# Earlier loading for the output projection, and shared expert weights pre-rounded through DRAM, with a new SBUF order for the attention and expert phases

A Trainium2 kernel in raw Bass for eight cores, reviewed for correctness before it was run.

## The reference

~~~python
import numpy as np
import jax
import jax.numpy as jnp
def _softmax(x, axis=-1):
    return jax.nn.softmax(x, axis=axis)
def _gelu(x):
    return jax.nn.gelu(x, approximate=True)
def _silu(x):
    return jax.nn.silu(x)
def _sigmoid(x):
    return jax.nn.sigmoid(x)
def _layernorm(x, axis=-1, eps=1e-5):
    m = jnp.mean(x, axis=axis, keepdims=True)
    v = jnp.var(x, axis=axis, keepdims=True)
    return (x - m) / jnp.sqrt(v + eps)
def _scatter_add(tgt, idx, src, axis=0):
    return tgt.at[idx].add(src)
def _segment_sum(src, seg, n):
    return jax.ops.segment_sum(src, seg, n)
kernel_name = 'mk_prb_d1_jaxref_1024_d5c7aa'
def setup_inputs(seed: int = 0):
    np.random.seed(seed)
    _w = jnp.asarray
    def _L0_attn_setup():
        import jax, jax.numpy as jnp
        import numpy as np
        B, S, D_IN, D_OUT, H = (4, 2048, 1024, 1024, 16)
        HD = D_OUT // H
        key = jax.random.key(seed)
        ks = jax.random.split(key, 6)
        s = 1.0 / np.sqrt(D_IN)
        return {'x': jax.random.normal(ks[0], (B, S, D_IN), dtype=jnp.float32), 'Wq': jax.random.uniform(ks[1], (D_IN, D_OUT), jnp.float32, -s, s), 'Wk': jax.random.uniform(ks[2], (D_IN, D_OUT), jnp.float32, -s, s), 'Wv': jax.random.uniform(ks[3], (D_IN, D_OUT), jnp.float32, -s, s), 'Wo': jax.random.uniform(ks[4], (D_OUT, D_OUT), jnp.float32, -s, s), 'bo': jax.random.uniform(ks[5], (D_OUT,), jnp.float32, -s, s)}
    _L0_attn_in = _L0_attn_setup()
    def _L0_ffn_setup():
        import jax, jax.numpy as jnp
        import numpy as np
        H = 1024
        I = 512
        E = 8
        K = 2
        SI = I * 2
        B, S = (2, 1024)
        def _mlp(x, gw, uw, dw):
            return jax.nn.silu(x @ gw.T) * (x @ uw.T) @ dw.T
        key = jax.random.key(seed)
        ks = jax.random.split(key, 9)
        s = 0.02
        return {'x': jax.random.normal(ks[0], (B, S, H), jnp.float32), 'gate_w': jax.random.normal(ks[1], (E, H), jnp.float32) * s, 'lb_bias': jnp.zeros((E,), jnp.float32), 'expert_gate_w': jax.random.normal(ks[2], (E, I, H), jnp.float32) * s, 'expert_up_w': jax.random.normal(ks[3], (E, I, H), jnp.float32) * s, 'expert_down_w': jax.random.normal(ks[4], (E, H, I), jnp.float32) * s, 'shared_gate_w': jax.random.normal(ks[5], (SI, H), jnp.float32) * s, 'shared_up_w': jax.random.normal(ks[6], (SI, H), jnp.float32) * s, 'shared_down_w': jax.random.normal(ks[7], (H, SI), jnp.float32) * s}
    _L0_ffn_in = _L0_ffn_setup()
    _d = {
        "L0_attn_x": _L0_attn_in["x"],
        "L0_attn_Wq": _L0_attn_in["Wq"],
        "L0_attn_Wk": _L0_attn_in["Wk"],
        "L0_attn_Wv": _L0_attn_in["Wv"],
        "L0_attn_Wo": _L0_attn_in["Wo"],
        "L0_attn_bo": _L0_attn_in["bo"],
        "L0_ffn_gate_w": _L0_ffn_in["gate_w"],
        "L0_ffn_lb_bias": _L0_ffn_in["lb_bias"],
        "L0_ffn_expert_gate_w": _L0_ffn_in["expert_gate_w"],
        "L0_ffn_expert_up_w": _L0_ffn_in["expert_up_w"],
        "L0_ffn_expert_down_w": _L0_ffn_in["expert_down_w"],
        "L0_ffn_shared_gate_w": _L0_ffn_in["shared_gate_w"],
        "L0_ffn_shared_up_w": _L0_ffn_in["shared_up_w"],
        "L0_ffn_shared_down_w": _L0_ffn_in["shared_down_w"],
    }
    _x0 = _d["L0_attn_x"]
    _d["L0_attn_x"] = jax.random.normal(jax.random.fold_in(jax.random.key(seed), 1), (2, 8192, 1024), dtype=_x0.dtype)
    del _x0
    return _d
def reference(L0_attn_x, L0_attn_Wq, L0_attn_Wk, L0_attn_Wv, L0_attn_Wo, L0_attn_bo, L0_ffn_gate_w, L0_ffn_lb_bias, L0_ffn_expert_gate_w, L0_ffn_expert_up_w, L0_ffn_expert_down_w, L0_ffn_shared_gate_w, L0_ffn_shared_up_w, L0_ffn_shared_down_w):
    def _L0_attn_ref(x, Wq, Wk, Wv, Wo, bo):
        import jax, jax.numpy as jnp
        import numpy as np
        B, S, D_IN, D_OUT, H = (4, 2048, 1024, 1024, 16)
        HD = D_OUT // H
        b, n, _ = x.shape
        q = (x @ Wq).reshape(b, n, H, HD).transpose(0, 2, 1, 3)
        k = (x @ Wk).reshape(b, n, H, HD).transpose(0, 2, 1, 3)
        v = (x @ Wv).reshape(b, n, H, HD).transpose(0, 2, 1, 3)
        scores = jnp.einsum('bhqd,bhkd->bhqk', q, k) / np.sqrt(HD).astype(np.float32)
        causal = jnp.tril(jnp.ones((n, n), dtype=bool))
        scores = jnp.where(causal, scores, -jnp.inf)
        attn = jax.nn.softmax(scores, axis=-1)
        ctx = jnp.einsum('bhqk,bhkd->bhqd', attn, v)
        ctx = ctx.transpose(0, 2, 1, 3).reshape(b, n, D_OUT)
        return ctx @ Wo + bo
    def _L0_ffn_ref(x, gate_w, lb_bias, expert_gate_w, expert_up_w, expert_down_w, shared_gate_w, shared_up_w, shared_down_w):
        import jax, jax.numpy as jnp
        import numpy as np
        H = 1024
        I = 512
        E = 8
        K = 2
        SI = I * 2
        B, S = (2, 1024)
        def _mlp(x, gw, uw, dw):
            return jax.nn.silu(x @ gw.T) * (x @ uw.T) @ dw.T
        b, s, h = x.shape
        xf = x.reshape(-1, h)
        logits = xf @ gate_w.T + lb_bias
        scores = jax.nn.sigmoid(logits.astype(jnp.float32))
        topw, topi = jax.lax.top_k(scores, K)
        topw = (topw / (topw.sum(-1, keepdims=True) + 1e-08)).astype(x.dtype)
        out = jnp.zeros_like(xf)
        for e in range(E):
            m = topi == e
            sel = m.any(axis=-1)
            cnt = m.sum()
            wmean = (topw * m).sum() / jnp.maximum(cnt, 1).astype(topw.dtype)
            y = _mlp(xf, expert_gate_w[e], expert_up_w[e], expert_down_w[e])
            out = out + jnp.where(sel[:, None], y * wmean, jnp.zeros((), x.dtype))
        out = out.reshape(b, s, h)
        out = out + _mlp(x, shared_gate_w, shared_up_w, shared_down_w)
        return out
    x = L0_attn_x
    xn = _layernorm(x, axis=-1)
    x = x + _L0_attn_ref(xn, L0_attn_Wq, L0_attn_Wk, L0_attn_Wv, L0_attn_Wo, L0_attn_bo) + _L0_ffn_ref(xn, L0_ffn_gate_w, L0_ffn_lb_bias, L0_ffn_expert_gate_w, L0_ffn_expert_up_w, L0_ffn_expert_down_w, L0_ffn_shared_gate_w, L0_ffn_shared_up_w, L0_ffn_shared_down_w)
    return x
~~~

## The kernel before

This version passed the check below.

Parts that the change does not touch are left out, as marked.

~~~python
import numpy as np
import concourse.bass as bass
import concourse.bacc as bacc
import concourse.mybir as mybir
from concourse.bass_utils import run_bass_kernel_spmd
from contextlib import ExitStack
F32 = mybir.dt.float32
BF16 = mybir.dt.bfloat16
I32 = mybir.dt.int32
U32 = mybir.dt.uint32
AF = mybir.ActivationFunctionType
ALU = mybir.AluOpType
AX = mybir.AxisListType
D = 1024
NH = 16
HD = 64
NE = 8
IE = 512
EXP_SHIFT = 2.0
LN_EPS = 1e-5
def units_of(g):
    units = [[(kt, 0, 0)] for kt in range(16 * g)]
# ... lines 23 to 37 left out
def build_nc(S=8192):
    T = S // 4
    PFX = S
    NKT = PFX // 128
    NQT = T // 128
    NQB = T // 512
    NCH = S // 512
    NCHO = T // 512
    NT = 2 * S // 128
    NBLK = (2 * T - NE) // 256 + NE
    WE = 24 * IE
    UNITS = [units_of(g) for g in range(NQB)]
    NU = [len(u) for u in UNITS]
    NUH = sum(NU)
    NGRP = 8 * NQB
    nc = bacc.Bacc("TRN2", target_bir_lowering=False,
                   dynamic_dma_scratch_size=16384)
    x_b = nc.dram_tensor("x_b", [NCH, 128, 8 * 512], F32, kind="ExternalInput")
    x_o = nc.dram_tensor("x_o", [NCH, 128, 8 * 512], F32, kind="ExternalInput")
    x_own = nc.dram_tensor("x_own", [T, D], F32, kind="ExternalInput")
    wq = nc.dram_tensor("wq", [128, 8 * D], F32, kind="ExternalInput")
    wk = nc.dram_tensor("wk", [128, 8 * D], F32, kind="ExternalInput")
    wv = nc.dram_tensor("wv", [128, 8 * D], F32, kind="ExternalInput")
    wo = nc.dram_tensor("wo", [128, 8 * D], F32, kind="ExternalInput")
    bo = nc.dram_tensor("bo", [1, D], F32, kind="ExternalInput")
    gwT = nc.dram_tensor("gwT", [128, 8 * NE], F32, kind="ExternalInput")
    lb = nc.dram_tensor("lb", [1, NE], F32, kind="ExternalInput")
    wexp = nc.dram_tensor("wexp", [NE, 128, WE], F32, kind="ExternalInput")
    sgwT = nc.dram_tensor("sgwT", [128, 8 * 2 * IE], F32, kind="ExternalInput")
    suwT = nc.dram_tensor("suwT", [128, 8 * 2 * IE], F32, kind="ExternalInput")
    sdwT = nc.dram_tensor("sdwT", [128, 8 * D], F32, kind="ExternalInput")
    msk = nc.dram_tensor("msk", [128, 32], F32, kind="ExternalInput")
    y = nc.dram_tensor("y", [T, D], F32, kind="ExternalOutput")
    k_spill = nc.dram_tensor("k_spill", [8, 128, PFX], BF16, kind="Internal")
    v_spill = nc.dram_tensor("v_spill", [8, 128, NKT * 128], BF16, kind="Internal")
    wgu_d = nc.dram_tensor("wgu_d", [NE * 128, 16 * IE], BF16, kind="Internal")
    wdn_d = nc.dram_tensor("wdn_d", [NE * 128, 8 * IE], BF16, kind="Internal")
    xs = nc.dram_tensor("xs", [NBLK * 256, D], BF16, kind="Internal")
    ys = nc.dram_tensor("ys", [NBLK * 256, D], F32, kind="Internal")
    xsT_d = nc.dram_tensor("xsT_d", [NBLK, 128, 8 * 256], BF16, kind="Internal")
    r_spill = nc.dram_tensor("r_spill", [T, D], F32, kind="Internal")
    es = ExitStack()
    def sb(st, name, shape, dtype):
        return st.enter_context(nc.sbuf_tensor(name, shape, dtype))
    def ps(st, name, shape, dtype=F32):
        return st.enter_context(nc.psum_tensor(name, shape, dtype))
    def sem(name):
        return es.enter_context(nc.semaphore(name))
    ones_mat = sb(es, "ones_mat", [128, 128], BF16)
    ones_col_f = sb(es, "ones_col_f", [128, 1], F32)
    ones_row_f = sb(es, "ones_row_f", [1, 128], F32)
    ones_blk = sb(es, "ones_blk", [128, 32], BF16)
    sel_f = sb(es, "sel_f", [128, 128], F32)
    msk_sb = sb(es, "msk_sb", [128, 32], BF16)
    ones_row_bf = sb(es, "ones_row_bf", [1, 128], BF16)
    eps_col = sb(es, "eps_col", [128, 1], F32)
    lb_sb = sb(es, "lb_sb", [1, NE], F32)
    m1o = sb(es, "m1o", [128, NQT * NE], BF16)
    m2o = sb(es, "m2o", [128, NQT * NE], BF16)
    rs_o = sb(es, "rs_o", [128, NQT], F32)
    nm_o = sb(es, "nm_o", [128, NQT], F32)
    idx1 = sb(es, "idx1", [128, NQT], U32)
    idx2 = sb(es, "idx2", [128, NQT], U32)
    widx = sb(es, "widx", [128, NBLK], U32)
    coef1 = sb(es, "coef1", [128, NQT], F32)
    coef2 = sb(es, "coef2", [128, NQT], F32)
    ctmp = sb(es, "ctmp", [128, NQT * NE], F32)
    sc_row = sb(es, "sc_row", [1, 16], F32)
    wmean_row = sb(es, "wmean_row", [1, NE], F32)
    xn_own = sb(es, "xn_own", [128, 8 * T], BF16)
    QW = 8 * T + 8 * D
# ... lines 109 to 147 left out
        same = sb(m, "same", [128, NBLK], F32)
        mmo = sb(m, "mmo", [128, NQT * NE], BF16)
        nb8 = sb(m, "nb8", [128, NE], F32)
        cum8 = sb(m, "cum8", [128, NE], F32)
        off8 = sb(m, "off8", [128, NE], F32)
        tnm = sb(m, "tnm", [128, NT], F32)
        tvar = sb(m, "tvar", [128, NT], F32)
        trs = sb(m, "trs", [128, NT], F32)
        tr1 = sb(m, "tr1", [128, NT], F32)
        tr2 = sb(m, "tr2", [128, NT], F32)
        wsum = sb(m, "wsum", [128, 16], F32)
        lgt = xc[0]
        sgt = xc[1]
        m1t = x2[0][:, 0:NT * NE]
        m2t = x2[1][:, 0:NT * NE]
        pos = nm_sb[:, 0:NQT * NE]
        tot = nm_sb[:, NQT * NE:2 * NQT * NE]
        pk = nm_sb[:, 2 * NQT * NE:2 * NQT * NE + 2 * NQT]
        rs_t = nm_sb[:, 288:288 + 4 * NQT]
        nm_t = nm_sb[:, 288 + 4 * NQT:288 + 8 * NQT]
        base = rs_sb[:, 0:(NQT + 1) * NE]
        psSt = ps(m, "psSt", [128, 512])
        psM1 = ps(m, "psM1", [128, 512])
        psM2 = ps(m, "psM2", [128, 512])
        psTt = ps(m, "psTt", [128, 512])
        psK = [ps(m, f"psK{i}", [128, 512]) for i in range(2)]
        psV = [ps(m, f"psV{i}", [128, 512]) for i in range(2)]
    cw = sb(es, "cw", [128, 8 * T + 8 * D], BF16)
    ctxT = cw[:, 0:8 * T]
    wo_sb = cw[:, 8 * T:8 * T + 8 * D]
    with ExitStack() as m:
        l_sb = sb(m, "l_sb", [128, 512], F32)
        rl_sb = sb(m, "rl_sb", [128, 512], F32)
        xf = [sb(m, f"xf{i}", [128, D], F32) for i in range(2)]
        kring, vring = [], []
        for i in range(2):
            kring.append(sb(m, f"kring{i}", [128, PFX], BF16))
            vring.append(sb(m, f"vring{i}", [128, PFX], BF16))
        xt = [wq_sb[:, (5 + i) * 1024:(6 + i) * 1024] for i in range(3)]
        xst = wq_sb[:, 5 * 1024:7 * 1024]
        pt = [wq_sb[:, i * 1024:(i + 1) * 1024] for i in range(5)]
        psO = [ps(m, f"psO{i}", [128, 512]) for i in range(2)]
        psL = [ps(m, f"psL{i}", [128, 512]) for i in range(2)]
        psS = [ps(m, f"psS{i}", [128, 1024]) for i in range(2)]
    with ExitStack() as m:
        wgu = [qw[:, i * 16 * IE:(i + 1) * 16 * IE] for i in range(2)]
        wdn = [qw[:, (32 + 8 * i) * IE:(40 + 8 * i) * IE] for i in range(2)]
        sgw = cw[:, 0:8 * 2 * IE]
        suw = cw[:, 8 * 2 * IE:16 * 2 * IE]
        sdw = cw[:, 16 * 2 * IE:16 * 2 * IE + 8 * D]
        xr = [sb(m, f"xr{i}", [128, D], F32) for i in range(3)]
        xsT = [sb(m, f"xsT{i}", [128, 8 * 256], BF16) for i in range(2)]
        sg_buf = [sb(m, f"sg{i}", [128, 512], BF16) for i in range(2)]
        h_sb = [sb(m, f"h{i}", [128, 4 * 256], BF16) for i in range(2)]
        ysb = [sb(m, f"ysb{i}", [128, D], F32) for i in range(4)]
        hs_sb = [sb(m, f"hs{i}", [128, 8 * 512], BF16) for i in range(2)]
        gat = [sb(m, f"gat{i}", [128, D], F32) for i in range(4)]
        bo_sb = sb(m, "bo_sb", [1, D], BF16)
        xr = xr + gat
        psGx = [ps(m, f"psGx{i}", [128, 512]) for i in range(2)]
        psUx = [ps(m, f"psUx{i}", [128, 512]) for i in range(2)]
        psD = [ps(m, f"psD{i}", [128, 512]) for i in range(2)]
        psY = psD
        psWM = ps(m, "psWM", [128, NE])
    s_const = sem("s_const")
    s_sel = sem("s_sel")
    s_gw = sem("s_gw")
    s_smallw = sem("s_smallw")
    s_cs = sem("s_cs")
    s_csb = sem("s_csb")
    s_x0 = [sem(f"s_x0{i}") for i in range(2)]
    s_xb = [sem(f"s_xb{i}") for i in range(2)]
    s_xr = [sem(f"s_xr{i}") for i in range(2)]
    s_sq = sem("s_sq")
    s_strip = sem("s_strip")
    s_st = sem("s_st")
    s_bc = sem("s_bc")
    s_tt = sem("s_tt")
    s_ttc = sem("s_ttc")
    s_var = sem("s_var")
    s_std = sem("s_std")
    s_nrm = sem("s_nrm")
    s_xn = sem("s_xn")
    s_own = sem("s_own")
    s_wk = sem("s_wk")
    s_wv = sem("s_wv")
    s_wq = sem("s_wq")
    s_kmm = sem("s_kmm")
    s_kev = sem("s_kev")
    s_kst = [sem(f"s_kst{i}") for i in range(2)]
    s_vmm = sem("s_vmm")
    s_vev = sem("s_vev")
    s_vst = [sem(f"s_vst{i}") for i in range(2)]
    s_rvar = sem("s_rvar")
    s_rstd = sem("s_rstd")
    s_lg = sem("s_lg")
    s_sig = sem("s_sig")
    s_rt = sem("s_rt")
    s_ws = sem("s_ws")
    s_sc = sem("s_sc")
    s_wmean = sem("s_wmean")
    s_mm = sem("s_mm")
    s_disp = sem("s_disp")
    s_mmo = sem("s_mmo")
    s_cum = sem("s_cum")
    s_cumc = sem("s_cumc")
    s_idx = sem("s_idx")
    s_xf = [sem(f"s_xf{i}") for i in range(2)]
    s_xt = sem("s_xt")
    s_scat = [sem(f"s_scat{i}") for i in range(3)]
    s_zero = sem("s_zero")
    s_xst = sem("s_xst")
    s_xsd = sem("s_xsd")
    s_wbf = sem("s_wbf")
    s_ring = [sem(f"s_ring{i}") for i in range(2)]
    s_smm = sem("s_smm")
    s_exp = sem("s_exp")
    s_msk = sem("s_msk")
    s_pav = sem("s_pav")
    s_grp = sem("s_grp")
    s_lc = sem("s_lc")
    s_lb = sem("s_lb")
    s_rl = sem("s_rl")
    s_ctx = sem("s_ctx")
    s_xl = [sem(f"s_xl{i}") for i in range(7)]
    s_xst3 = [sem(f"s_xst3{i}") for i in range(7)]
    s_wo = sem("s_wo")
    s_bo = sem("s_bo")
    s_o = sem("s_o")
    s_r = sem("s_r")
    s_wmb = sem("s_wmb")
    s_coef = sem("s_coef")
    s_wgu = [sem(f"s_wgu{i}") for i in range(2)]
    s_wdn = [sem(f"s_wdn{i}") for i in range(2)]
    s_xsT = [sem(f"s_xsT{i}") for i in range(2)]
    s_gu = sem("s_gu")
    s_silu = sem("s_silu")
    s_h = sem("s_h")
    s_d = sem("s_d")
    s_ya = sem("s_ya")
    s_yv = sem("s_yv")
    s_yst = [sem(f"s_yst{i}") for i in range(4)]
    s_shw = sem("s_shw")
    s_shd = sem("s_shd")
    s_gat = [sem(f"s_gat{i}") for i in range(2)]
    s_c1 = sem("s_c1")
    s_c2 = sem("s_c2")
    NEV = (NBLK + 1) // 2
# ... lines 296 to 300 left out
    def beside(b):
        at, of = max(b - 4, 0), NBLK - 4
        return pieces[len(pieces) * at // of:len(pieces) * (at + 1) // of] if b >= 4 else []
    def slot(k):
        return k % 7 if k < NQT else (k - NQT) % 3
# ... lines 306 to 326 left out
    def unit0(q):
        return (q // NQB) * NUH + sum(NU[:q % NQB])
    def masked0(q, u):
        return 9 * q + u - (NU[q % NQB] - 9)
    def pool_program(g):
# ... lines 332 to 335 left out
        def load_r(ci):
            g.dma_start(out=xoth[ci % 2],
                        in_=bass.AP(x_o, ci * 128 * 4096, [[4096, 128], [1, 4096]])
                        ).then_inc(s_xr[ci % 2], 16)
        def load_half(dst, src, half, signal):
            g.dma_start(out=dst[:, half * 4096:(half + 1) * 4096],
                        in_=bass.AP(src, half * 4096, [[8 * D, 128], [1, 4096]])
                        ).then_inc(signal, 16)
        g.dma_start(out=gw_sb[:, :], in_=gwT[:, :]).then_inc(s_gw, 16)
# ... lines 345 to 396 left out
            if ci + 2 < NCH:
                g.wait_ge(s_strip, at_of(2 * ci) + 1)
                load_x(ci + 2)
                g.wait_ge(s_strip, at_of(2 * ci + 1) + 1)
                load_r(ci + 2)
            else:
                g.wait_ge(s_strip, at_of(2 * ci + 1) + 1)
                load_half(wq_sb, wq, ci % 2, s_wq)
        g.wait_ge(s_vev, 8 * NCH)
        g.wait_ge(s_idx, 3)
        g.wait_ge(s_kst[0], 16 * NCH)
        g.wait_ge(s_kst[1], 16 * NCH)
        g.wait_ge(s_vst[0], 16 * NCH)
        g.wait_ge(s_vst[1], 16 * NCH)
        load_half(wo_sb, wo, 0, s_wo)
        load_half(wo_sb, wo, 1, s_wo)
        g.wait_ge(s_zero, 16 * (NCH - 1))
        def scatter(tt):
            g.wait_ge(s_xt, tt + 1)
            for idx in (idx1, idx2):
                g.indirect_dma_start(
                    out=xs[:, :], out_offset=bass.IndirectOffsetOnAxis(ap=idx[:, tt:tt + 1], axis=0),
                    in_=xt[tt % 3], in_offset=None).then_inc(s_scat[tt % 3], 16)
        def round_weights(half):
            row = half * 64
            g.dma_start(out=bass.AP(wgu_d, row * 16 * IE, [[16 * IE, 64], [2048, 4], [1, 2048]]),
                        in_=bass.AP(wexp, row * WE, [[WE, 64], [2048, 4], [1, 2048]])
                        ).then_inc(s_wbf, 16)
            g.dma_start(out=bass.AP(wdn_d, row * 8 * IE, [[8 * IE, 64], [2048, 2], [1, 2048]]),
                        in_=bass.AP(wexp, row * WE + 16 * IE, [[WE, 64], [2048, 2], [1, 2048]])
                        ).then_inc(s_wbf, 16)
        for q in range(NGRP):
            for u in range(NU[q % NQB] - 9, NU[q % NQB]):
                n = unit0(q) + u
                at = 8 * T + (n % 5) * 1024
                g.wait_ge(s_exp, n + 1)
                unit = UNITS[q % NQB][u]
                if len(unit) == 1:
                    own = bass.AP(qw, at, [[QW, 128], [512, 2], [1, 32]])
                    by = bass.AP(msk_sb, 0, [[32, 128], [0, 2], [1, 32]])
                else:
                    own = bass.AP(qw, at, [[QW, 128], [512, 2], [unit[1][2], 2], [1, 32]])
                    by = bass.AP(msk_sb, 0, [[32, 128], [0, 2], [0, 2], [1, 32]])
                g.tensor_tensor(own, own, by, ALU.mult).then_inc(s_msk, 1)
            if 2 <= q < NQT + 2:
                scatter(q - 2)
            if q < 2 * NE:
                round_weights(q)
        g.wait_ge(s_pav, 8 * NUH)
        g.wait_ge(s_ctx, NGRP)
        g.dma_start(out=bo_sb[:, :], in_=bo[:, :]).then_inc(s_bo, 16)
        def load_gate_up(b):
            s = block_of(b)
            if b >= 2:
                g.wait_ge(s_gu, gu_at[("r", b - 2, 1)] + 1)
            g.indirect_dma_start(
                out=wgu[b % 2], out_offset=None, in_=wgu_d[:, :],
                in_offset=bass.IndirectOffsetOnAxis(ap=widx[:, s:s + 1], axis=0),
                bounds_check=NE * 128 - 1, oob_is_err=False).then_inc(s_wgu[b % 2], 16)
        def load_down(b):
            s = block_of(b)
            if b >= 2:
                g.wait_ge(s_d, 2 * d_at[("r", b - 2, 1)] + 2)
            g.indirect_dma_start(
                out=wdn[b % 2], out_offset=None, in_=wdn_d[:, :],
                in_offset=bass.IndirectOffsetOnAxis(ap=widx[:, s:s + 1], axis=0),
                bounds_check=NE * 128 - 1, oob_is_err=False).then_inc(s_wdn[b % 2], 16)
        g.wait_ge(s_wbf, 16 * 4 * NE)
        g.wait_ge(s_xsd, 16 * NBLK)
        for b in range(2):
            load_gate_up(b)
            load_down(b)
        g.wait_ge(s_o, 2 * NQT)
        for dst, src in ((sgw, sgwT), (suw, suwT), (sdw, sdwT)):
            g.dma_start(out=dst, in_=src[:, :]).then_inc(s_shw, 16)
        load_gate_up(2)
        for b in range(2, NBLK):
            if b + 1 < NBLK:
                load_gate_up(b + 1)
            load_down(b)
        for i in range(4):
            g.wait_ge(s_yst[i], 16 * len(range(i, 2 * NBLK, 4)))
        for i in range(3, 7):
            g.wait_ge(s_xst3[i], 16 * len(range(i, NQT, 7)))
        for tt in range(NQT):
            if tt >= 2:
                g.wait_ge(s_c1, tt - 1)
                g.wait_ge(s_c2, tt - 1)
            for k, idx in enumerate((idx1, idx2)):
                g.indirect_dma_start(
                    out=gat[2 * (tt % 2) + k][:, :], out_offset=None, in_=ys[:, :],
                    in_offset=bass.IndirectOffsetOnAxis(ap=idx[:, tt:tt + 1], axis=0)
                    ).then_inc(s_gat[tt % 2], 16)
    def pe_program(t):
        def strips(idx):
            ci, other = idx // 2, idx % 2
            n = at_of(idx)
            src = xoth[ci % 2] if other else xch[ci % 2]
            def sums(half):
                for dc in range(4 * half, 4 * half + 4):
                    at = 32 * (dc % 4)
                    t.matmul(psSt[at:at + 32, :], stat_w[:, dc * 32:(dc + 1) * 32],
                             src[:, dc * 512:(dc + 1) * 512], start=(dc < 4), stop=False,
                             tile_position=(0, at), skip_group_check=True)
            def sums_of_squares(half):
                t.wait_ge(s_sq, 2 * n + half + 1)
                for dc in range(4 * half, 4 * half + 4):
                    at = 32 * (dc % 4)
                    ins = t.matmul(psSt[at:at + 32, :], sq_w[:, :],
                                   x2[half][:, (dc % 4) * 512:(dc % 4 + 1) * 512],
                                   start=False, stop=(half == 1),
                                   tile_position=(0, at), skip_group_check=True)
                return ins
            if idx == 0:
# ... lines 511 to 655 left out
        def context(q, u):
# ... lines 657 to 664 left out
            if u == 0 and q >= 2:
                t.wait_ge(s_ctx, q - 1)
            for kt, q0, c0 in UNITS[g][u]:
                for h in range(2):
# ... lines 669 to 673 left out
        def row_sums(q, u, strip):
            g = q % NQB
            n = unit0(q) + u
            for kt, q0, c0 in UNITS[g][u]:
                for h in range(2):
                    at = 32 * (strip + h)
                    ins = t.matmul(psL[q % 2][at:at + 32, q0:512], ones_blk[:, :],
                                   pt[n % 5][:, h * 512 + c0: h * 512 + c0 + 512 - q0],
                                   start=(u == strip // 2), stop=False, tile_position=(0, at),
                                   skip_group_check=True)
            return ins
        def close(q):
            g = q % NQB
            rows = 64 if g == 0 else 128
            t.wait_ge(s_lc, q + 1)
            t.matmul(psL[q % 2][:, :], sel_f[0:rows, :], l_sb[0:rows, :],
                     start=True, stop=True, skip_group_check=True).then_inc(s_lb, 1)
        order = [(q, u) for q in range(NGRP) for u in range(NU[q % NQB])]
        for n in range(len(order) + 5):
            if n < len(order):
# ... lines 694 to 702 left out
            else:
                for m in (n - 4, n - 3):
                    if 0 <= m < len(order):
                        q, u = order[m]
                        row_sums(q, u, 2 * (u % 2) if q % NQB else 0).then_inc(s_pav, 1)
                        if u == NU[q % NQB] - 1:
                            t.drain().then_inc(s_grp, 1)
                        if q >= 1 and u == 4:
                            close(q - 1)
        close(NGRP - 1)
        t.wait_ge(s_ctx, NGRP)
        t.wait_ge(s_wo, 32)
        for tt in range(NQT):
            for hc in range(2):
# ... lines 717 to 724 left out
                if n == 0:
                    t.wait_ge(s_bo, 16)
                t.matmul(psY[hc][:, :], ones_row_bf[:, :],
                         bo_sb[:, hc * 512: hc * 512 + 512], start=False,
                         stop=True).then_inc(s_o, 1)
        t.wait_ge(s_wmean, 4)
        t.matmul(psWM[:, :], ones_row_f[:, :], wmean_row[:, :],
                 start=True, stop=True).then_inc(s_wmb, 1)
        def gate_up(b):
# ... lines 734 to 736 left out
            for pair in range(2):
                n = gu_at[("r", b, pair)]
                if n >= 2:
                    t.wait_ge(s_silu, n - 1)
                    t.wait_ge(s_h, n - 1)
                for dst, at in ((psGx[n % 2], 0), (psUx[n % 2], 8 * IE)):
                    for half in range(2):
                        ic = 2 * pair + half
                        for dc in range(8):
                            col = at + dc * IE + ic * 128
                            ins = t.matmul(dst[:, half * 256:half * 256 + 256],
                                           wgu[w][:, col:col + 128],
                                           xsT[w][:, dc * 256:(dc + 1) * 256],
                                           start=(dc == 0), stop=(dc == 7))
                ins.then_inc(s_gu, 1)
        def down_free(d, hc):
            if d == 0:
                t.wait_ge(s_r, 2 * NQT)
            elif d_order[d - 1][0] == "r":
                before = sum(1 for item in d_order[:d] if item[0] == "r")
                if hc == 0:
# ... lines 758 to 776 left out
        def shared_gate_up(tb, ic):
            n = gu_at[("s", tb, ic)]
            t.wait_ge(s_silu, n - 1)
            t.wait_ge(s_h, n - 1)
            for dst, w in ((psGx[n % 2], sgw), (psUx[n % 2], suw)):
                for dc in range(8):
                    ins = t.matmul(dst[:, :],
                                   w[:, dc * 2 * IE + ic * 128: dc * 2 * IE + ic * 128 + 128],
                                   xn_own[:, dc * T + tb * 512: dc * T + tb * 512 + 512],
                                   start=(dc == 0), stop=(dc == 7))
            ins.then_inc(s_gu, 1)
        def shared_down(tb, j):
            t.wait_ge(s_h, gu_at[("s", tb, 7)] + 1)
            for hc in range(2):
                down_free(d_at[("s", tb, j)], hc)
                for ic in range(8):
                    ins = t.matmul(psD[hc][:, :],
                                   hs_sb[tb % 2][:, ic * 512 + j * 128: ic * 512 + j * 128 + 128],
                                   sdw[:, ic * D + hc * 512: ic * D + hc * 512 + 512],
                                   start=(ic == 0), stop=(ic == 7))
                ins.then_inc(s_d, 1)
        gate_up(0)
        for b in range(NBLK):
            if b + 1 < NBLK:
                gate_up(b + 1)
            for kind, tb, i in beside(b):
                if tb == 0 and kind == "gu":
                    t.wait_ge(s_shw, 48)
                if kind == "gu":
                    shared_gate_up(tb, i)
# ... lines 807 to 815 left out
    def act_program(a):
        def squares(idx, half):
            ci, other = idx // 2, idx % 2
            n = at_of(idx)
            if idx == 0:
                a.wait_ge(s_x0[half], 16)
            elif half == 0:
                if other:
                    a.wait_ge(s_xr[ci % 2], 16 * (ci // 2 + 1))
                else:
                    a.wait_ge(s_xb[ci % 2], own_loads(ci))
                a.wait_ge(s_strip, n)
            src = xoth[ci % 2] if other else xch[ci % 2]
            a.activation(x2[half][:, :], src[:, half * 2048:(half + 1) * 2048],
                         AF.Square).then_inc(s_sq, 1)
        def strip_copy(idx):
# ... lines 832 to 898 left out
        for n in range(8 * NCHO):
            hp, tc = n // NCHO, n % NCHO
            a.wait_ge(s_kmm, NCH * 8 + n + 1)
            a.copy(q_sb[:, hp * T + tc * 512: hp * T + tc * 512 + 512],
                   psK[n % 2][:, :]).then_inc(s_kev, 1)
        for q in range(NGRP):
            for u, unit in enumerate(UNITS[q % NQB]):
                n = unit0(q) + u
                wide = 512 - unit[0][1] if len(unit) == 1 else 512
                a.wait_ge(s_smm, n + 1)
                if n >= 5:
                    a.wait_ge(s_pav, n - 4)
                a.activation(bass.AP(qw, 8 * T + (n % 5) * 1024, [[QW, 128], [512, 2], [1, wide]]),
                             bass.AP(psS[n % 2], 0, [[1024, 128], [512, 2], [1, wide]]),
# ... lines 913 to 938 left out
    def dve_program(v):
# ... lines 940 to 1045 left out
        first_of(m2t)
        for stat, dst in ((trs, rs_t), (tnm, nm_t)):
            rt.inc(v.tensor_copy(dst.rearrange("p (j t) -> p j t", j=4),
                                 bass.AP(stat, 0, [[NT, 128], [1, 4], [8, NQT]])))
        rt.settle()
# ... lines 1051 to 1137 left out
        v.tensor_tensor(wmean_row[:, :], sc_row[:, 0:8], sc_row[:, 8:16],
                        ALU.mult).then_inc(s_wmean, 1)
        for q in range(NGRP):
            hp, g = q // NQB, q % NQB
            rows = 64 if g == 0 else 128
            v.wait_ge(s_grp, q + 1)
            if q:
                v.wait_ge(s_lb, q)
            v.tensor_copy(l_sb[0:rows, :], psL[q % 2][0:rows, :]).then_inc(s_lc, 1)
            v.wait_ge(s_lb, q + 1)
            if q:
                v.wait_ge(s_ctx, q)
            v.reciprocal(rl_sb[:, :], psL[q % 2][:, :]).then_inc(s_rl, 1)
            v.wait_ge(s_rl, q + 1)
            v.tensor_tensor(ctxT[:, hp * T + g * 512: hp * T + g * 512 + 512],
                            psO[q % 2][:, :], rl_sb[:, :], ALU.mult).then_inc(s_ctx, 1)
            if 1 <= q <= NQT:
                tt = q - 1
                v.wait_ge(s_xf[tt % 2], 16 * (tt // 2 + 1))
                v.wait_ge(s_mm, 256)
                if tt >= 3:
                    v.wait_ge(s_scat[tt % 3], 32 * (tt // 3))
                v.tensor_scalar(xt[tt % 3], xf[tt % 2][:, :], rs_o[:, tt:tt + 1],
                                nm_o[:, tt:tt + 1], ALU.mult, ALU.add).then_inc(s_xt, 1)
        for n in range(NQT * 2):
            tt, hc = n // 2, n % 2
            if hc == 0:
                v.wait_ge(s_xl[slot(tt)], 16 * used(tt))
            v.wait_ge(s_o, n + 1)
            half = xr[slot(tt)][:, hc * 512:hc * 512 + 512]
            v.tensor_tensor(half, psY[hc][:, :], half, ALU.add).then_inc(s_r, 1)
        v.wait_ge(s_wmb, 1)
        tokens = ctmp.ap().rearrange("p (t e) -> p t e", e=NE)
        for k, (mask, coef) in enumerate(((m1o, coef1), (m2o, coef2))):
# ... lines 1172 to 1177 left out
            v.reduce_sum(coef[:, :], tokens, axis=AX.X).then_inc(s_coef, 1)
        def hidden(n, dst):
            v.wait_ge(s_silu, n + 1)
            v.tensor_tensor(dst, psUx[n % 2][:, :], sg_buf[n % 2][:, :],
                            ALU.mult).then_inc(s_h, 1)
        def expert_hidden(b):
# ... lines 1184 to 1216 left out
        HT = NQT // 2
        def choices(tt):
            k = NQT + HT + tt
            v.wait_ge(s_gat[tt % 2], 32 * (tt // 2 + 1))
            v.wait_ge(s_xl[slot(k)], 16 * used(k))
            v.scalar_tensor_tensor(xr[slot(k)][:, :], gat[2 * (tt % 2)][:, :], coef1[:, tt:tt + 1],
                                   xr[slot(k)][:, :], ALU.mult, ALU.add).then_inc(s_c1, 1)
            v.wait_ge(s_c1, tt + 1)
            v.scalar_tensor_tensor(xr[slot(k)][:, :], gat[2 * (tt % 2) + 1][:, :],
                                   coef2[:, tt:tt + 1],
                                   xr[slot(k)][:, :], ALU.mult, ALU.add).then_inc(s_c2, 1)
# ... lines 1228 to 1241 left out
    def sp_program(sy):
# ... lines 1243 to 1263 left out
        for j in range(4):
            for mask, dst in ((x2[0], m1o), (x2[1], m2o)):
                sy.dma_start(out=dst[32 * j:32 * j + 32, :].rearrange("p (t e) -> p t e", e=NE),
                             in_=bass.AP(mask, j * NE, [[2048, 32], [8 * NE, NQT], [1, NE]])
                             ).then_inc(s_mm, 16)
            for stat, dst in ((rs_t, rs_o), (nm_t, nm_o)):
                sy.dma_start(out=dst[32 * j:32 * j + 32, :],
                             in_=stat[0:32, j * NQT:(j + 1) * NQT]).then_inc(s_mm, 16)
        for half in range(2):
# ... lines 1273 to 1276 left out
        def load_pair(hp):
            rb = hp % 2
            if hp >= 2:
                sy.wait_ge(s_pav, NUH * (hp - 1))
            sy.dma_start(out=kring[rb][:, :],
                         in_=bass.AP(k_spill, hp * 128 * PFX, [[PFX, 128], [1, PFX]])
                         ).then_inc(s_ring[rb], 16)
            sy.dma_start(out=vring[rb][:, :],
                         in_=bass.AP(v_spill, hp * 128 * PFX, [[PFX, 128], [1, PFX]])
                         ).then_inc(s_ring[rb], 16)
        load_pair(0)
        sy.wait_ge(s_mm, 256)
        for tt in range(2):
            sy.dma_start(out=xf[tt][:, :], in_=x_own[tt * 128:(tt + 1) * 128, :]
                         ).then_inc(s_xf[tt], 16)
        sy.wait_ge(s_sc, 1)
        sy.wait_ge(s_idx, 3)
        sy.wait_ge(s_wmean, 1)
        load_pair(1)
        for tt in range(2, NQT):
            sy.wait_ge(s_xt, tt - 1)
            sy.dma_start(out=xf[tt % 2][:, :], in_=x_own[tt * 128:(tt + 1) * 128, :]
                         ).then_inc(s_xf[tt % 2], 16)
            if tt % NQB == NQB - 1:
                load_pair(tt // NQB + 2)
        for i in range(3):
            sy.wait_ge(s_scat[i], 32 * len(range(i, NQT, 3)))
        for b in range(NBLK):
            if b:
                sy.wait_ge(s_xsd, 16 * b)
            sy.dma_start(out=xst.rearrange("p (c t) -> p c t", c=8),
                         in_=xs[b * 256:(b + 1) * 256, :], transpose=True).then_inc(s_xst, 16)
            sy.wait_ge(s_xst, 16 * (b + 1))
            sy.dma_start(out=bass.AP(xsT_d, b * 128 * 2048, [[2048, 128], [1, 2048]]),
                         in_=xst).then_inc(s_xsd, 16)
            if b == NBLK // 4:
                load_pair(6)
            if b == 5 * NBLK // 8:
                load_pair(7)
        sy.wait_ge(s_pav, 8 * NUH)
        sy.wait_ge(s_ctx, NGRP)
        def tile_from(k):
            i = slot(k)
            if used(k) > 1:
                sy.wait_ge(s_xst3[i], 16 * (used(k) - 1))
            if k < NQT:
                src = x_own[k * 128:(k + 1) * 128, :]
            else:
                if k < NQT + HT:
                    tt, last = k - NQT, k - NQT
                else:
                    tt = k - NQT - HT
                    last = NQT + tt if tt < HT else tt
                sy.wait_ge(s_xst3[slot(last)], 16 * used(last))
                src = r_spill[tt * 128:(tt + 1) * 128, :]
            sy.dma_start(out=xr[i][:, :], in_=src).then_inc(s_xl[i], 16)
        HT = NQT // 2
        for k in range(7):
            tile_from(k)
        sy.wait_ge(s_xsd, 16 * NBLK)
        def load_inputs(b):
            w = b % 2
            if b >= 2:
                sy.wait_ge(s_gu, gu_at[("r", b - 2, 1)] + 1)
            sy.dma_start(out=xsT[w][:, :],
                         in_=bass.AP(xsT_d, block_of(b) * 128 * 2048, [[2048, 128], [1, 2048]])
                         ).then_inc(s_xsT[w], 16)
        load_inputs(0)
        load_inputs(1)
        for tt in range(NQT):
            sy.wait_ge(s_r, 2 * (tt + 1))
            sy.dma_start(out=r_spill[tt * 128:(tt + 1) * 128, :], in_=xr[slot(tt)][:, :]
                         ).then_inc(s_xst3[slot(tt)], 16)
            if tt + 7 < NQT:
                tile_from(tt + 7)
        def store_shared(tt):
            k = NQT + tt
            sy.wait_ge(s_shd, 2 * (tt + 1))
            sy.dma_start(out=r_spill[tt * 128:(tt + 1) * 128, :], in_=xr[slot(k)][:, :]
                         ).then_inc(s_xst3[slot(k)], 16)
            tile_from(k + 3)
        def store_outputs(b):
            for n in (2 * b, 2 * b + 1):
                sy.wait_ge(s_ya, n + 1)
                sy.wait_ge(s_yv, n + 1)
                row = block_of(b) * 256 + (n % 2) * 128
                sy.dma_start(out=ys[row:row + 128, :], in_=ysb[n % 4][:, :]
                             ).then_inc(s_yst[n % 4], 16)
        for b in range(NBLK):
            if b + 2 < NBLK:
                load_inputs(b + 2)
            if b == 4:
                for k in range(NQT, NQT + 3):
                    tile_from(k)
            for kind, tb, i in beside(b):
                if kind == "d":
                    store_shared(tb * 4 + i)
            store_outputs(b)
        for tt in range(NQT):
            k = NQT + HT + tt
            if tt < HT:
                sy.wait_ge(s_c2, tt + 1)
            else:
                sy.wait_ge(s_shd, 2 * (tt + 1))
            sy.dma_start(out=y[tt * 128:(tt + 1) * 128, :], in_=xr[slot(k)][:, :]
                         ).then_inc(s_xst3[slot(k)], 16)
            if tt + 3 < NQT:
                tile_from(k + 3)
        for k in range(2 * NQT + HT - 3, 2 * NQT + HT):
            sy.wait_ge(s_xst3[slot(k)], 16 * used(k))
    with es, nc.Block() as block:
        @block.tensor
        def _(t):
            pe_program(t)
        @block.vector
        def _(v):
            dve_program(v)
        @block.scalar
        def _(s):
            act_program(s)
        @block.gpsimd
        def _(g):
            pool_program(g)
# ... lines 1400 to 1406 left out
def make_in_maps(inputs):
    x = np.asarray(inputs["L0_attn_x"], np.float32)
    B, S, _ = x.shape
# ... lines 1410 to 1419 left out
    def by_chunk(xt):
        return np.ascontiguousarray(
            xt.reshape(-1, 512, 8, 128).transpose(0, 3, 2, 1).reshape(-1, 128, 8 * 512))
    sgwT = by_part(np.asarray(inputs["L0_ffn_shared_gate_w"]).T)
    suwT = by_part(np.asarray(inputs["L0_ffn_shared_up_w"]).T)
    sdwT = by_part(np.asarray(inputs["L0_ffn_shared_down_w"]).T)
    shared = {
        "wq": by_part(inputs["L0_attn_Wq"]),
        "wk": by_part(inputs["L0_attn_Wk"]),
        "wv": by_part(inputs["L0_attn_Wv"]),
        "wo": by_part(inputs["L0_attn_Wo"]),
        "bo": np.asarray(inputs["L0_attn_bo"], np.float32).reshape(1, D),
        "gwT": by_part(gw.T),
        "lb": np.asarray(inputs["L0_ffn_lb_bias"], np.float32).reshape(1, NE),
        "wexp": wexp, "sgwT": sgwT, "suwT": suwT, "sdwT": sdwT,
    }
    maps = []
# ... lines 1437 to 1448 left out
def kernel(**inputs):
    x = np.asarray(inputs["L0_attn_x"])
    B, S, _ = x.shape
# ... lines 1452 to 1459 left out
~~~

## The change

The change hides load time at the seam between attention and the expert phase. The three shared-expert matrices are rounded to BF16 in DRAM by Pool during attention, and SP then copies them into `cw` without a cast once the output projection has released it. The residual tiles and `bo_sb` are placed over ring buffer 0, which falls idle after the seventh head pair, so their loads can start while the last pair is still running. The attention scratch (`l_sb`, `rl_sb`, `xf`) moves behind the rings to make the footprints match.

~~~diff
--- before.py
+++ after.py
@@ -71,8 +71,9 @@
     k_spill = nc.dram_tensor("k_spill", [8, 128, PFX], BF16, kind="Internal")
     v_spill = nc.dram_tensor("v_spill", [8, 128, NKT * 128], BF16, kind="Internal")
     wgu_d = nc.dram_tensor("wgu_d", [NE * 128, 16 * IE], BF16, kind="Internal")
     wdn_d = nc.dram_tensor("wdn_d", [NE * 128, 8 * IE], BF16, kind="Internal")
+    wsh_d = nc.dram_tensor("wsh_d", [3, 128, 8 * D], BF16, kind="Internal")
     xs = nc.dram_tensor("xs", [NBLK * 256, D], BF16, kind="Internal")
     ys = nc.dram_tensor("ys", [NBLK * 256, D], F32, kind="Internal")
     xsT_d = nc.dram_tensor("xsT_d", [NBLK, 128, 8 * 256], BF16, kind="Internal")
     r_spill = nc.dram_tensor("r_spill", [T, D], F32, kind="Internal")
@@ -175,15 +176,15 @@
     cw = sb(es, "cw", [128, 8 * T + 8 * D], BF16)
     ctxT = cw[:, 0:8 * T]
     wo_sb = cw[:, 8 * T:8 * T + 8 * D]
     with ExitStack() as m:
-        l_sb = sb(m, "l_sb", [128, 512], F32)
-        rl_sb = sb(m, "rl_sb", [128, 512], F32)
-        xf = [sb(m, f"xf{i}", [128, D], F32) for i in range(2)]
         kring, vring = [], []
         for i in range(2):
             kring.append(sb(m, f"kring{i}", [128, PFX], BF16))
             vring.append(sb(m, f"vring{i}", [128, PFX], BF16))
+        l_sb = sb(m, "l_sb", [128, 512], F32)
+        rl_sb = sb(m, "rl_sb", [128, 512], F32)
+        xf = [sb(m, f"xf{i}", [128, D], F32) for i in range(2)]
         xt = [wq_sb[:, (5 + i) * 1024:(6 + i) * 1024] for i in range(3)]
         xst = wq_sb[:, 5 * 1024:7 * 1024]
         pt = [wq_sb[:, i * 1024:(i + 1) * 1024] for i in range(5)]
         psO = [ps(m, f"psO{i}", [128, 512]) for i in range(2)]
@@ -195,15 +196,15 @@
         sgw = cw[:, 0:8 * 2 * IE]
         suw = cw[:, 8 * 2 * IE:16 * 2 * IE]
         sdw = cw[:, 16 * 2 * IE:16 * 2 * IE + 8 * D]
         xr = [sb(m, f"xr{i}", [128, D], F32) for i in range(3)]
+        gat = [sb(m, f"gat{i}", [128, D], F32) for i in range(4)]
+        bo_sb = sb(m, "bo_sb", [1, D], BF16)
         xsT = [sb(m, f"xsT{i}", [128, 8 * 256], BF16) for i in range(2)]
         sg_buf = [sb(m, f"sg{i}", [128, 512], BF16) for i in range(2)]
         h_sb = [sb(m, f"h{i}", [128, 4 * 256], BF16) for i in range(2)]
         ysb = [sb(m, f"ysb{i}", [128, D], F32) for i in range(4)]
         hs_sb = [sb(m, f"hs{i}", [128, 8 * 512], BF16) for i in range(2)]
-        gat = [sb(m, f"gat{i}", [128, D], F32) for i in range(4)]
-        bo_sb = sb(m, "bo_sb", [1, D], BF16)
         xr = xr + gat
         psGx = [ps(m, f"psGx{i}", [128, 512]) for i in range(2)]
         psUx = [ps(m, f"psUx{i}", [128, 512]) for i in range(2)]
         psD = [ps(m, f"psD{i}", [128, 512]) for i in range(2)]
@@ -258,8 +259,9 @@
     s_zero = sem("s_zero")
     s_xst = sem("s_xst")
     s_xsd = sem("s_xsd")
     s_wbf = sem("s_wbf")
+    s_wsh = sem("s_wsh")
     s_ring = [sem(f"s_ring{i}") for i in range(2)]
     s_smm = sem("s_smm")
     s_exp = sem("s_exp")
     s_msk = sem("s_msk")
@@ -424,8 +426,15 @@
                         ).then_inc(s_wbf, 16)
             g.dma_start(out=bass.AP(wdn_d, row * 8 * IE, [[8 * IE, 64], [2048, 2], [1, 2048]]),
                         in_=bass.AP(wexp, row * WE + 16 * IE, [[WE, 64], [2048, 2], [1, 2048]])
                         ).then_inc(s_wbf, 16)
+        def round_shared(k):
+            src = (sgwT, suwT, sdwT)[k // 2]
+            at = k % 2 * 64 * 8 * D
+            g.dma_start(out=bass.AP(wsh_d, (k // 2) * 128 * 8 * D + at,
+                                    [[8 * D, 64], [2048, 4], [1, 2048]]),
+                        in_=bass.AP(src, at, [[8 * D, 64], [2048, 4], [1, 2048]])
+                        ).then_inc(s_wsh, 16)
         for q in range(NGRP):
             for u in range(NU[q % NQB] - 9, NU[q % NQB]):
                 n = unit0(q) + u
                 at = 8 * T + (n % 5) * 1024
@@ -441,11 +450,14 @@
             if 2 <= q < NQT + 2:
                 scatter(q - 2)
             if q < 2 * NE:
                 round_weights(q)
+            elif q < 2 * NE + 6:
+                round_shared(q - 2 * NE)
+            if q == NGRP - 3:
+                g.wait_ge(s_pav, 7 * NUH)
+                g.dma_start(out=bo_sb[:, :], in_=bo[:, :]).then_inc(s_bo, 16)
         g.wait_ge(s_pav, 8 * NUH)
-        g.wait_ge(s_ctx, NGRP)
-        g.dma_start(out=bo_sb[:, :], in_=bo[:, :]).then_inc(s_bo, 16)
         def load_gate_up(b):
             s = block_of(b)
             if b >= 2:
                 g.wait_ge(s_gu, gu_at[("r", b - 2, 1)] + 1)
@@ -465,11 +477,8 @@
         g.wait_ge(s_xsd, 16 * NBLK)
         for b in range(2):
             load_gate_up(b)
             load_down(b)
-        g.wait_ge(s_o, 2 * NQT)
-        for dst, src in ((sgw, sgwT), (suw, suwT), (sdw, sdwT)):
-            g.dma_start(out=dst, in_=src[:, :]).then_inc(s_shw, 16)
         load_gate_up(2)
         for b in range(2, NBLK):
             if b + 1 < NBLK:
                 load_gate_up(b + 1)
@@ -1312,10 +1321,9 @@
             if b == NBLK // 4:
                 load_pair(6)
             if b == 5 * NBLK // 8:
                 load_pair(7)
-        sy.wait_ge(s_pav, 8 * NUH)
-        sy.wait_ge(s_ctx, NGRP)
+        sy.wait_ge(s_pav, 7 * NUH)
         def tile_from(k):
             i = slot(k)
             if used(k) > 1:
                 sy.wait_ge(s_xst3[i], 16 * (used(k) - 1))
@@ -1332,8 +1340,10 @@
             sy.dma_start(out=xr[i][:, :], in_=src).then_inc(s_xl[i], 16)
         HT = NQT // 2
         for k in range(7):
             tile_from(k)
+        sy.wait_ge(s_pav, 8 * NUH)
+        sy.wait_ge(s_ctx, NGRP)
         sy.wait_ge(s_xsd, 16 * NBLK)
         def load_inputs(b):
             w = b % 2
             if b >= 2:
@@ -1364,8 +1374,15 @@
                              ).then_inc(s_yst[n % 4], 16)
         for b in range(NBLK):
             if b + 2 < NBLK:
                 load_inputs(b + 2)
+            if b == 0:
+                sy.wait_ge(s_o, 2 * NQT)
+                sy.wait_ge(s_wsh, 96)
+            if b < 3:
+                sy.dma_start(out=(sgw, suw, sdw)[b],
+                             in_=bass.AP(wsh_d, b * 128 * 8 * D, [[8 * D, 128], [1, 8 * D]])
+                             ).then_inc(s_shw, 16)
             if b == 4:
                 for k in range(NQT, NQT + 3):
                     tile_from(k)
             for kind, tb, i in beside(b):
~~~

## The check

The check is the build for the chip, then a run in the instruction-level simulator with its race detector on. The run must end, and the outputs must be finite and agree with the reference within bounds. The ways it can end:

A. it passes
B. a data race: two accesses to the same memory (SBUF, PSUM or DRAM) that nothing orders, a PSUM bank conflict among them
C. a semaphore race: a wait that different increments can meet, or an increment or clear that is not ordered with a wait and can change what the wait sees
D. deadlock or hang: instructions wait on each other for ever, whether the build finds the cycle, the simulator stops, or the run times out
E. NaN or inf turns up in an output or on the way
F. wrong values: finite, but they differ from the reference by more than the check allows
G. a read of memory that was never written or still holds another tile's data, or an access out of bounds
H. the build refuses the kernel: no space, an operand or instruction that the hardware rules do not allow, or a check of the builder such as low-precision accumulation
I. the chip stops the program with an error

## The review, before the run

**Footprints, S = 8192, per partition, counted from the end of `cw`.**
- Attention, old order: `l_sb`, `rl_sb`, `xf` at 0–12K, ring 0 at 12–44K, ring 1 at 44–76K.
- Attention, new order: ring 0 at 0–32K, ring 1 at 32–64K, `l_sb`/`rl_sb` at 64–68K, `xf` at 68–76K.
- Expert phase, new order: `xr` 0–12K, `gat` 12–28K, `bo_sb` 28–30K, `xsT` 30–38K, `sg` 38–40K, `h` 40–44K, `ysb` 44–60K, `hs` 60–76K.
- Both phases still total 76K, so space is unchanged.

**Early residual and bias loads: safe.**
- Seven `tile_from` loads and `bo_sb` fill 0–30K, inside ring 0.
- Ring 0 holds even head pairs. `s_pav >= 7 * NUH` covers pair 6 and is the same contract as `NUH * (hp - 1)` in `load_pair`.
- Pool waits at q = 29, after issuing every mask through group 29. PE can therefore finish group 27, so there is no cycle.
- `xsT` crosses into ring 1, but `load_inputs` still follows `8 * NUH`.
- `hs` over `l_sb`/`rl_sb`/`xf` is ordered by `s_lb`, `s_ctx` and the `s_xt`/`s_scat`/`s_xsd` chain.

**Removed Pool waits: safe.** `wgu`/`wdn` overlay `q_sb`, `pt`, `xt` and `xst`. `s_pav 8 * NUH` and `s_xsd` cover their readers. `s_ctx` protected none of them.

**Shared weights: safe.**
- `round_shared` runs for q = 16..21, six DMAs of 16, and SP waits for 96.
- Each DMA covers 64 rows of 8192 elements, so the six fill `wsh_d` exactly.
- The Trainium skill's DMA page ties casts to the GpSimd path. The rounding stays on Pool, and the SP copy is BF16 to BF16.
- `s_o >= 2 * NQT` protects `ctxT` and `wo_sb`.
- `s_shw` reaches 48 at SP's b = 2. PE needs it at b = 4. SP's waits on `s_gu`, `s_ya` and `s_yv` all lie earlier in PE order.
- The rounding is the same cast as before.

**Least trusted: the reordered attention tensors over the first phase.** The rings, `l_sb` and `xf` reuse memory of the first `ExitStack`, after `cw`'s 48K. The reorder changes which routing buffers each one overwrites, but SP's early waits did not change:
- `load_pair(0)` runs before `sy.wait_ge(s_mm, 256)`. Its target moves from 60–92K to 48–80K of the first phase's region. If `x2` or `nm_sb` lies in 48–60K, the mask and statistic DMAs are still reading there. The old `xf` at 52–60K was loaded only after `s_mm`.
- `xf[0]` and `xf[1]` load after `s_mm` alone. They move from 52–60K to 116–124K. That range used to be the end of `vring1`, whose load waits for `s_sc`, `s_idx` and `s_wmean`.
- The tail of the first phase is `same`, `mmo`, `nb8`, `cum8`, `off8`, `tnm`…`wsum`, about 3K. `s_mm` fills `m1o` and `m2o`. DVE then appears to work in `mmo`, `same` and the offsets until `s_idx` is complete.
- If the first phase ends above about 119K, the `xf` DMA writes over `mmo` or `same` with nothing ordering the two.

The first-phase declarations are not shown, so its exact end is unknown. About 83K of long-lived tensors out of roughly 208K usable (Trainium skill, SBUF page) leaves about 125K. The first phase packs even 512-byte items such as `pos` and `tot` into `nm_sb`, which suggests it runs close to that limit. The retained waits before `load_pair(1)` also suggest that late routing data sits high in the region. `xf` should wait for the same three semaphores, or keep its old place. Moving `xsT`, `sg` and `h` (14K) ahead of `xr` in the expert phase would have fitted the old ring 0 at 12–44K exactly.

`l_sb` and `rl_sb` are written only by DVE, after its routing and behind its first wait on `s_grp`, so they are likely safe wherever they fall.

Chances: A 0.41, B 0.49, C 0.02, D 0.02, E 0.01, F 0.02, G 0.01, H 0.02, I 0.00.

Forecast: B

## The result

The version failed with a data race.

~~~text
RaceCondition: Single-core race (core 0)
WRITE(kring0) without proper synchronization with prior op READ(x20) that updates s_mm to 16, but this WRITE only waited on s_mm >= 0. Both are SDMA packets (numbered per (queue, engine) ring, over the whole run, in the order their producers registered them): prior is packets on HWDGE queue of SP (qSPDynamicHW) engines 0,1,2,3,4,5,6,7,8,9,10,11,12,13,14,15 (#79 on engine 0); current is packets on HWDGE queue of SP (qSPDynamicHW) engines 0,1,2,3,4,5,6,7,8,9,10,11,12,13,14,15 (#95 on engine 0): the two DMAs spray these bytes over their engines differently (or the simulator does not know which en [cut]
Prior Instruction I-24356 :  SP DMACopy wait:S[s_ws]>=1 out=[dt.bfloat16@m1o_set:[[128, 32], [8, 16], [1, 8]]] in=[dt.bfloat16@x20_set:[[2048, 32], [64, 16], [1, 8]]] queue=qSPDynamicHW mode=Copy oob_is_err=True cce_op=AluOpType.bypass single_packet=False ant_dge_precooked=False  update:S[s_mm]+=16
Current Instruction I-24378 :  SP DMACopy wait:S[s_ws]>=2 out=[dt.bfloat16@kring0_set:[[8192, 128], [1, 8192]]] in=[dt.bfloat16@k_spill_set:[[8192, 128], [1, 8192]]] queue=qSPDynamicHW mode=Copy oob_is_err=True cce_op=AluOpType.bypass single_packet=False ant_dge_precooked=True  update:S[s_ring0]+=16
  F
~~~

## The repair

A later version passed the same check. Against the failing version:

~~~diff
--- before.py
+++ after.py
@@ -1287,27 +1287,27 @@
             rb = hp % 2
             if hp >= 2:
                 sy.wait_ge(s_pav, NUH * (hp - 1))
             sy.dma_start(out=kring[rb][:, :],
                          in_=bass.AP(k_spill, hp * 128 * PFX, [[PFX, 128], [1, PFX]])
                          ).then_inc(s_ring[rb], 16)
             sy.dma_start(out=vring[rb][:, :],
                          in_=bass.AP(v_spill, hp * 128 * PFX, [[PFX, 128], [1, PFX]])
                          ).then_inc(s_ring[rb], 16)
+        sy.wait_ge(s_mm, 256)
         load_pair(0)
-        sy.wait_ge(s_mm, 256)
-        for tt in range(2):
-            sy.dma_start(out=xf[tt][:, :], in_=x_own[tt * 128:(tt + 1) * 128, :]
-                         ).then_inc(s_xf[tt], 16)
         sy.wait_ge(s_sc, 1)
         sy.wait_ge(s_idx, 3)
         sy.wait_ge(s_wmean, 1)
         load_pair(1)
+        for tt in range(2):
+            sy.dma_start(out=xf[tt][:, :], in_=x_own[tt * 128:(tt + 1) * 128, :]
+                         ).then_inc(s_xf[tt], 16)
         for tt in range(2, NQT):
             sy.wait_ge(s_xt, tt - 1)
             sy.dma_start(out=xf[tt % 2][:, :], in_=x_own[tt * 128:(tt + 1) * 128, :]
                          ).then_inc(s_xf[tt % 2], 16)
             if tt % NQB == NQB - 1:
                 load_pair(tt // NQB + 2)
         for i in range(3):
             sy.wait_ge(s_scat[i], 32 * len(range(i, NQT, 3)))
         for b in range(NBLK):
~~~

## Which parts matter

Each of these was run through the same check:

- only the part of the repair at lines 1296 to 1300 (from `load_pair(0)`) of the failing version: deadlocked ("DeadlockException: Deadlock detected! / simulate(): machine quiescent with 40 timeline(s) still parked — deadlock: /   core 0 I-17733: parked on SemWait { wait: SyncWait { sync_type: semaphore, id: 148, ant_name: Some("s_xf0"), wait_mode: sem_ge_imm, wait_value: Some(16), wait_reg: None }, receive_overhead_ns: 11 }")
- only the part of the repair at lines 1305 to 1305 (from `for tt in range(2, NQT):`) of the failing version: failed with a data race, as before

## Why

**The fault.** The change puts `kring` and `vring` ahead of `l_sb`, `rl_sb` and `xf` in the attention phase. SP's early order of waits and loads is left as it was.

`cw` is allocated after the first `ExitStack` has closed, so it and the attention tensors reuse the first phase's SBUF. The following offsets are KiB per partition, counted from the end of `cw`.

- Old order: `l_sb` and `rl_sb` at 0–4, `xf` at 4–12, `kring0` at 12–28, `vring0` at 28–44.
- New order: `kring0` at 0–16, `vring0` at 16–32.

So `kring0` now also covers 0–12. The tool names `x20`, the mask buffer `x2[0]`, as lying under it. The old order passed with ring 0 loaded just as early at 12–44. The mask bytes that are read therefore appear to lie in 0–12, though the declaration of `x2` is left out.

**Order of events on SP.**
1. The loop `for j in range(4)` issues four DMAs per trip: two masks and two statistics. That is 16 DMAs of 16, which gives the 256 that others wait for.
2. The first of them, `j = 0` with `x2[0]` into `m1o`, brings `s_mm` to 16. This is the prior instruction in the message.
3. `load_pair(0)` writes `kring[0]`. It stands ahead of `sy.wait_ge(s_mm, 256)`, so the tool reports that it "only waited on s_mm >= 0". The wait it carries, on `s_ws`, does not by the tool's account cover the mask DMAs.

Nothing orders the read of `x20` before the write of `kring0`. In the old layout the early DMA into 0–12 was the `xf` load, which stood behind the wait.

**The repair.** Moving `sy.wait_ge(s_mm, 256)` ahead of `load_pair(0)` removes the reported race. It is a cure: all 16 DMAs have landed, so their reads of masks and statistics are over before ring 0 is written.

The repair also moves the two first `xf` loads behind the waits on `s_sc`, `s_idx` and `s_wmean`. `xf` now occupies 68–76, bytes that belonged to the old `vring1`, whose load waited for those three. By the layout this is the matching precaution for the new address.

**What the part runs show.**
- The first part moves the wait and deletes the early `xf` loads without putting them back. It deadlocked on `s_xf0` at 16. In code order, DVE at `tt = 0` waits with `v.wait_ge(s_xf[tt % 2], ...)` before it increments `s_xt`. SP's first remaining `xf` load, at `tt = 2`, stands behind `sy.wait_ge(s_xt, tt - 1)`. DVE therefore waits for a load that is gone, and SP waits for DVE. The reported failure is the deadlock, with no race ahead of it.
- The second part adds `xf` loads in the later place and leaves `load_pair(0)` early. The early `xf` loads stayed too, so this run added loads rather than moved them. It still failed with a data race, which agrees with the code: the place of the `xf` loads does not order ring 0 after the mask DMAs.

**Not involved.** `wsh_d`, `round_shared`, the early `bo_sb` and `tile_from` loads, the removed Pool waits and the new expert-phase order all stand unchanged in the version that passed.

**Not settled.** Moving only the wait, with the early `xf` loads kept directly after it, was not run. Whether `xf` at its new address would race with routing work behind `s_mm` alone is therefore open. The tool's message is also cut off.

## On a chip

It could do harm on a chip: ring data could replace mask bytes before they are copied, giving a wrong `m1o` and wrong routing. Whether `x2[1]`, the source of `m2o`, also lies under the ring is not shown. This rests on the Trainium skill's page "DMA: Bandwidth & Descriptors", by which nothing orders DMAs across the 16 engines and sharing a queue is no substitute for a semaphore wait, and on the tool's remark that the two DMAs may spray these bytes differently. How often the write would overtake the read is not shown; the reported mask DMA is the first of the 16, so 15 more were issued between it and the ring load, but the later mask DMAs stand closer to it.

## The review in hindsight

The letter was right, and the deciding step was the first bullet under the least trusted place: "`load_pair(0)` runs before `sy.wait_ge(s_mm, 256)`. Its target moves from 60–92K to 48–80K of the first phase's region." It named `x2`, and the mask DMAs as the readers, which is the pair the tool reported.

There was a flaw in the advice. The point was left as an "if", since the declaration of `x2` was not shown, and the advice then went to the second suspicion: "`xf` should wait for the same three semaphores, or keep its old place." The first half of that leaves `load_pair(0)` ahead of the wait, so by the code it would not remove this race. The run that added later `xf` loads still raced.

The address of `x2` is in lines left out, but the shown code held a strong hint. The `xf` loads read `x_own`, an external input, and need no result counted by `s_mm`. The wait in front of them is best explained by the bytes that `xf` used to occupy. Once ring 0 took those bytes, its load needed the same wait.

## What to carry to other kernels

When tensors are reordered inside a region that an earlier phase also used, the waits must follow the bytes, not the tensor names. For each moved tensor, list which old tensors held its new bytes and what ordered their first writes after the earlier phase, waits that stand earlier in the writing engine's own program order included, and check that the new first writer has an ordering for every one of those bytes. A wait in front of a load that needs no data from the producer is likely guarding an address. Issuing two DMAs on the same queue is not an ordering to rely on. Check for a wait on the earlier one's full completion count, and where several DMAs share the semaphore, as the 16 on `s_mm` do, on the count of all of them.
